# A change to a kernel

A Trainium2 kernel in raw Bass. Each change is traced through the code before it is run; then its result is given, and at the end why.

## The inputs

From the reference program:

~~~python
kernel_name = 'mk_cond_resid_d2_seqx_r8_1a7272'
~~~

The reference program's inputs, by name, type and shape:

~~~text
x: float32 [32, 32, 256]
cond_2048: float32 [32, 256]
L1_cond_ada_w: float32 [256, 1536]
L1_cond_ada_b: float32 [1536]
L1_cond_qkv_w: float32 [256, 6144]
L1_cond_qkv_b: float32 [6144]
L1_cond_out_w: float32 [2048, 256]
L1_cond_out_b: float32 [256]
L1_cond_ffn_w1: float32 [256, 1024]
L1_cond_ffn_b1: float32 [1024]
L1_cond_ffn_w2: float32 [1024, 256]
L1_cond_ffn_b2: float32 [256]
~~~

## The kernel

This version passes the check below. Parts that the changes do not touch are left out, as marked.

~~~python
from contextlib import ExitStack
import concourse.bass as bass
from concourse import mybir
F32 = mybir.dt.float32
F32R = mybir.dt.float32r
ALU = mybir.AluOpType
ACT = mybir.ActivationFunctionType
AX_X = mybir.AxisListType.X
P = 128
HALVES = 2
EPS = 1e-6
def cond_resid_block_kernel(nc, x, cond, ada_w, ada_b, qkv_w, qkv_b, out_w, out_b,
                            ffn_w1, ffn_b1, ffn_w2, ffn_b2, out):
    B, T, C = x.shape
    TOK = B * T
    CT = C // P
    INNER = out_w.shape[0]
    NH = INNER // P
    GH = 4
    NG = NH // GH
    HT = TOK // HALVES
    HB = B // HALVES
    TG = HT // P
    QB = P // T
    MLP = ffn_w1.shape[1]
    MT = MLP // P
    ADA = ada_w.shape[1] // P
    SCALE = float(P) ** -0.5
    PIECE = 512
    UNIT_BANKS = 2 * GH + TG
    assert T == 32 and HT == PIECE and GH * P == PIECE and CT == 2 and MT == 8
    B_QKV, B_ADA = 0, 3 * NH
    B_OUT = B_ADA + ADA
    B_F1 = B_OUT + CT
    B_F2 = B_F1 + MT
    NBIAS = B_F2 + CT
    SHIFT1, SCALE1, GATE1, SHIFT2, SCALE2, GATE2 = range(6)
    ADA1 = 2 * CT
    PE_LAGS = [[0] + list(range(6, 17)), [0] + list(range(6, 17)), [0] + list(range(6, 17))]
    DVE_LAGS = [[j for j in range(1, T) if j not in lags] for lags in PE_LAGS]
    ND = len(PE_LAGS[0]) * CT
    DVE_STEPS = [sum(CT * (len(d) + 1) for d in DVE_LAGS[:n]) for n in range(4)]
    CHUNKS = [(0, HT // 2), (HT // 2, HT // 2), (HT, HT)]
    NC = len(CHUNKS)
    NORMS = CHUNKS + [(0, HT), (HT, HT)]
    with ExitStack() as ctx:
        def sb(name, shape, dt=F32):
            return ctx.enter_context(nc.sbuf_tensor(name, shape, dt))
        def sem(name):
            return ctx.enter_context(nc.semaphore(name))
        x0 = sb("x0", [P, CT, TOK])
        xc = sb("xc", [P, CT, TOK])
        x1h = sb("x1h", [P, CT, TOK], F32R)
        x1l = sb("x1l", [P, CT, TOK], F32R)
        yacc = sb("yacc", [P, CT, TOK])
        raw = sb("raw", [P, 8 * PIECE])
        wh = sb("wh", [P, 8 * PIECE], F32R)
        wl = sb("wl", [P, 8 * PIECE], F32R)
        pool = sb("pool", [P, 16 * PIECE])
        pt = sb("pt", [P, HALVES, TG, GH, P])
        oh = sb("oh", [P, GH, HT], F32R)
        ol = sb("ol", [P, GH, HT], F32R)
        sd = sb("sd", [P, PIECE])
        pe_ = sb("pexp", [P, PIECE])
        pn = sb("pnorm", [P, PIECE])
# ... lines 66 to 69 left out
        bT = sb("bT", [P, NBIAS])
        condT = sb("condT", [P, CT, B])
        adaT = sb("adaT", [P, ADA, B])
        bg = sb("bg", [P, 3, GH])
# ... lines 74 to 79 left out
        with nc.sbuf_tensor("diag", [P, ND, P], F32) as diag, \
                nc.sbuf_tensor("adaw", [P, CT, ada_w.shape[1]], F32) as adaw:
# ... lines 82 to 86 left out
        v_sb = pool[:, 4096:8192].rearrange("p (s g n) -> p s g n", s=HALVES, g=TG)
        xtok = pool[:, 6144:8192].rearrange("p (n c) -> p n c", c=C)
        hf = q_sb
        sq2 = k_sb
        otok = v_sb
        banks = [ctx.enter_context(nc.psum_tensor(f"bank{i}", [P, 512], F32)) for i in range(8)]
        PB, S_BANK, OB, YB = banks[0:3], banks[3], banks[4:6], banks[6:8]
        s_x = [sem(f"x_chunk{n}_loaded") for n in range(NC)]
        s_row = [sem("cond_loaded"), sem("biases_loaded")]
        s_adaw = [sem("adaw_first_loaded"), sem("adaw_rest_loaded")]
        s_raw = [sem(f"raw_{n}_loaded") for n in ("q", "k", "v", "o")]
        s_const, s_id0, s_zero = sem("constants_set"), sem("ident_zeroed"), sem("pt_zeroed")
        s_condt, s_cond = sem("cond_transposed"), sem("cond_copied")
        s_bt, s_btc = sem("biases_transposed"), sem("biases_copied")
        s_bgfree, s_bg = sem("group_biases_free"), sem("group_biases_copied")
# ... lines 102 to 104 left out
        s_cpe, s_cdve = sem("conv_pe_done"), sem("conv_dve_steps")
# ... lines 106 to 111 left out
        s_proj, s_ev = sem("projections"), sem("projections_copied")
        s_s, s_mx, s_sd, s_e = sem("scores"), sem("score_max"), sem("scores_less_max"), sem("exps")
        s_sum, s_rc, s_pn, s_pt = sem("exp_sums"), sem("sum_recips"), sem("probs"), sem("probs_transposed")
        s_pv, s_ohi, s_olo = sem("attn_out"), sem("attn_out_high"), sem("attn_out_low")
        s_y, s_ya = sem("out_proj"), sem("out_proj_added")
        s_res, s_xs, s_gt = sem("residual_gated"), sem("residuals_summed"), sem("ffn_gated")
        s_f1, s_hf, s_hhi = sem("ffn_hidden"), sem("gelu_done"), sem("hidden_high")
# ... lines 119 to 122 left out
        def part(t, ct, span):
            return t[:, ct, span[0]:span[0] + span[1]]
        def half(t, ct, n):
            return part(t, ct, (n * HT, HT))
        def by_batch(ap):
            return ap.rearrange("p (b t) -> p b t", t=T)
        def ada(chunk, ct, span):
            b0, nb = span[0] // T, span[1] // T
            return adaT[:, CT * chunk + ct, b0:b0 + nb].unsqueeze(2).to_broadcast([P, nb, T])
        def ln_in(n, ct):
            return part(xc if n < NC else yacc, ct, NORMS[n])
        def ln_c(n, ct):
            return part(yacc if n < NC else x0, ct, NORMS[n])
        def ln_sq(n, ct):
            if n < NC:
                return part(x0, ct, NORMS[n])
            return half(x0, ct, 1) if n == NC else sq2[:, ct, :]
        CONV_BANKS = [PB[0:2], YB, OB]
        STAT_BANK = [S_BANK, S_BANK, PB[0], YB[0], OB[0]]
        RSTD_BANK = [S_BANK, S_BANK, PB[0], PB[0], OB[0]]
        x_v = x.rearrange("(n q) t c -> (q t) n c", q=QB)
        out_v = out.rearrange("(n q) t c -> (q t) n c", q=QB)
        qkv_v = qkv_w.rearrange("(k p) n -> p k n", p=P)
# ... lines 146 to 148 left out
            def load_x(n):
                t0, nt = CHUNKS[n][0] // P, CHUNKS[n][1] // P
                sp.dma_start(xtok[:, t0:t0 + nt, :], x_v[:, t0:t0 + nt, :]).then_inc(s_x[n], 16)
            def load_adaw(i, c0, c1):
                sp.dma_start(adaw[:, :, c0:c1], ada_w.rearrange("(k p) n -> p k n", p=P)[:, :, c0:c1])\
                    .then_inc(s_adaw[i], 16)
# ... lines 155 to 192 left out
        def _(g):
# ... lines 194 to 205 left out
            def low_parts(hg, pieces):
                for p in pieces:
                    cols = slice(PIECE * p, PIECE * (p + 1))
                    g.wait_ge(s_whi, hg * 8 + (p + 1))
                    g.tensor_tensor(wl[:, cols], raw[:, cols], wh[:, cols].bitcast(F32), ALU.subtract)\
                        .then_inc(s_wlo, 1)
            def rstd(n):
                nt = NORMS[n][1] // P
                g.wait_ge(s_ve, n + 1)
                g.tensor_tensor(rs[:, 0:nt], ve[:, 0:nt], mhalf[:, 0:nt], ALU.pow).then_inc(s_rs, 1)
            low_parts(0, range(0, 2))
            rstd(0)
            low_parts(0, range(2, 6))
            g.memset(pt[:, :, :, :, :], 0.0).then_inc(s_zero, 1)
            rstd(1)
            low_parts(0, range(6, 8))
            rstd(2)
# ... lines 223 to 230 left out
            def hidden_low(n, m):
                g.wait_ge(s_hhi, MT * n + m + 1)
                g.tensor_tensor(hl[:, m, :], hf[:, m % 4, :], hh[:, m, :].bitcast(F32), ALU.subtract)\
                    .then_inc(s_hlo[0], 1)
# ... lines 235 to 241 left out
        def _(a):
            a.dma_start(crow[:, :], cond).then_inc(s_row[0], 16)
            def high_parts(hg, pieces):
                first = isinstance(hg, int) and hg == 0
                for p in pieces:
                    cols = slice(PIECE * p, PIECE * (p + 1))
                    if p % 2 == 0:
                        a.wait_ge(s_raw[p // 2], hg * 16 + 16)
                        if not first:
                            if p < 6:
                                a.wait_ge(s_proj, hg * 24 - 8 + 4 * (p // 2))
                            else:
                                a.wait_ge(s_y, hg * 4)
                    a.activation(wh[:, cols], raw[:, cols], ACT.Copy).then_inc(s_whi, 1)
# ... lines 256 to 269 left out
            def group_biases(hg, first, count):
                if not (isinstance(hg, int) and hg == 0):
                    if first == 0:
                        a.wait_ge(s_ev, hg * 24)
                    else:
                        a.wait_ge(s_ohi, hg * 8)
                    a.sem_inc(s_bgfree, 1)
                if isinstance(hg, int) and hg == 0:
                    a.wait_ge(s_btc, 1)
                src = bT[:, B_QKV:B_QKV + 3 * NH].rearrange("p (w g h) -> p w g h", w=3, g=NG)
                a.activation(bg[:, first:first + count, :], src[:, first:first + count, bass.ds(hg, 1), :]
                             .rearrange("p w g h -> p w (g h)"), ACT.Copy).then_inc(s_bg, 1)
            def squares(n):
                for ct in range(CT):
                    a.wait_ge(s_xm, CT * n + ct + 1)
                    a.activation(ln_sq(n, ct), ln_c(n, ct), ACT.Square).then_inc(s_sq, 1)
            def x1_high(n):
                for ct in range(CT):
                    a.wait_ge(s_x1f, CT * n + ct + 1)
                    a.activation(part(x1h, ct, NORMS[n]), ln_c(n, ct), ACT.Copy).then_inc(s_hi, 1)
# ... lines 290 to 298 left out
            def evac(hg, u, j):
                a.wait_ge(s_proj, hg * 24 + (12 * u + j + 1))
                src = PB[j % 3][:, :]
                if j < 2 * GH:
                    dst = (q_sb if j < GH else k_sb)[:, j % GH, :]
                    a.activation(dst, src, ACT.Identity, bias=bg[:, j // GH, j % GH:j % GH + 1])\
                        .then_inc(s_ev, 1)
                else:
                    a.activation(v_sb[:, u, j - 2 * GH, :], src, ACT.Copy).then_inc(s_ev, 1)
            def evac_chunk(j):
# ... lines 309 to 318 left out
                else:
                    a.activation(v_sb[:, 0, t0 // P + i - 4, :], PB[j % 3][:, :], ACT.Copy).then_inc(s_ev, 1)
            def exps(hg, u):
                a.wait_ge(s_sd, hg * 2 + (u + 1))
                a.activation(pe_[:, :], sd[:, :], ACT.Exp, scale=SCALE).then_inc(s_e, 1)
            def o_high(hg, prev, heads):
                for h in heads:
                    a.wait_ge(s_pv, hg * 8 + (4 * prev + h + 1))
                    a.activation(oh[:, h, :], OB[h % 2][:, :], ACT.Identity,
                                 bias=bg[:, 2, h:h + 1]).then_inc(s_ohi, 1)
            def second_half(hg, last=False):
                for j in (5, 6, 7, 8):
                    evac(hg, 1, j)
                    if j == 5:
                        high_parts(hg + 1, range(0, 2))
                high_parts(hg + 1, range(2, 4))
                if last:
                    squares(3)
                evac(hg, 1, 9)
                exps(hg, 1)
                evac(hg, 1, 10)
                evac(hg, 1, 11)
                high_parts(hg + 1, range(4, 6))
            def group(hg, last=False):
                group_biases(hg, 0, 2)
                a.wait_ge(s_bg, hg * 2)
                for j in range(4):
                    evac(hg, 0, j)
                o_high(hg, -1, (0, 1))
                evac(hg, 0, 4)
                o_high(hg, -1, (2, 3))
                group_biases(hg, 2, 1)
                for j in (5, 6, 7, 8, 9):
                    evac(hg, 0, j)
                    if j == 7:
                        high_parts(hg, range(6, 8))
                exps(hg, 0)
                evac(hg, 0, 10)
                evac(hg, 0, 11)
                a.wait_ge(s_bg, hg * 2 + 1)
                for j in range(4):
                    evac(hg, 1, j)
                o_high(hg, 0, (0, 1))
                evac(hg, 1, 4)
                o_high(hg, 0, (2, 3))
                second_half(hg, last)
            a.wait_ge(s_bg, 1)
            for j in range(UNIT_BANKS):
# ... lines 367 to 370 left out
                    x1_high(1)
            high_parts(0, range(6, 8))
            exps(0, 0)
            squares(2)
            o_high(0, 0, range(0, 4))
            x1_high(2)
            for j in range(5):
                evac(0, 1, j)
            second_half(0)
            with a.Fori(1, NG - 1) as hg:
                group(hg)
            group(NG - 1, last=True)
            o_high(NG, -1, (0, 1, 2))
            x1_high(3)
            o_high(NG, -1, (3,))
            high_parts(NG, range(6, 8))
            def hidden(n, m):
                a.wait_ge(s_f1, MT * n + m + 1)
                if MT * n + m >= 4:
                    a.wait_ge(s_hlo[m % 2], (MT * n + m - 4) // 2 + 1)
                a.activation(hf[:, m % 4, :], PB[m % 3][:, :], ACT.Gelu,
                             bias=bT[:, B_F1 + m:B_F1 + m + 1]).then_inc(s_hf, 1)
                a.wait_ge(s_hf, MT * n + m + 1)
                a.activation(hh[:, m, :], hf[:, m % 4, :], ACT.Copy).then_inc(s_hhi, 1)
# ... lines 395 to 405 left out
        def _(v):
# ... lines 407 to 412 left out
            def conv(n, i0, i1):
                for i in range(i0, i1):
                    j = DVE_LAGS[n][i]
                    for ct in range(CT):
                        xs = by_batch(part(x0, ct, CHUNKS[n]))
                        acc = by_batch(part(xc, ct, CHUNKS[n]))
                        w = condT[:, ct, T - 1 - j:T - j]
                        if i == 0:
                            v.scalar_tensor_tensor(out=acc[:, :, j:], in0=xs[:, :, :T - j], scalar=w,
                                                   in1=xs[:, :, j:], op0=ALU.mult, op1=ALU.add).then_inc(s_cdve, 1)
                            v.tensor_copy(acc[:, :, 0:j], xs[:, :, 0:j]).then_inc(s_cdve, 1)
                        else:
                            v.wait_ge(s_cdve, DVE_STEPS[n] + (CT * (ct + 1) if i == 1 else CT * (i + 1) + ct - 1))
                            v.scalar_tensor_tensor(out=acc[:, :, j:], in0=xs[:, :, :T - j], scalar=w,
                                                   in1=acc[:, :, j:], op0=ALU.mult, op1=ALU.add).then_inc(s_cdve, 1)
            def conv_sum(n):
                nt = CHUNKS[n][1]
                v.wait_ge(s_cdve, DVE_STEPS[n + 1])
                for ct in range(CT):
                    v.wait_ge(s_cpe, CT * n + ct + 1)
                    acc = part(xc, ct, CHUNKS[n])
                    v.tensor_tensor(acc, acc, CONV_BANKS[n][ct][:, 0:nt], ALU.add).then_inc(s_in, 1)
            def centre(n):
                v.wait_ge(s_mean, n + 1)
                v.wait_ge(s_in, CT * (n + 1))
                for ct in range(CT):
                    v.tensor_tensor(ln_c(n, ct), ln_in(n, ct), STAT_BANK[n][:, 0:NORMS[n][1]], ALU.subtract)\
                        .then_inc(s_xm, 1)
            def scale_up(n):
                for ct in range(CT):
                    v.wait_ge(s_sq, CT * n + ct + 1)
                    c = by_batch(ln_c(n, ct))
                    v.tensor_tensor(c, c, ada(SCALE1 if n < NC else SCALE2, ct, NORMS[n]), ALU.mult)\
                        .then_inc(s_sc, 1)
            def var_eps(n):
                nt = NORMS[n][1] // P
                v.wait_ge(s_var, n + 1)
                v.tensor_scalar(ve[:, 0:nt], STAT_BANK[n][:, 0:nt], EPS, None, ALU.add).then_inc(s_ve, 1)
            def norm(n):
                v.wait_ge(s_rb, n + 1)
                v.wait_ge(s_sc, CT * (n + 1))
                for ct in range(CT):
                    v.tensor_tensor(ln_c(n, ct), ln_c(n, ct), RSTD_BANK[n][:, 0:NORMS[n][1]], ALU.mult)\
                        .then_inc(s_mod, 1)
            def shift(n):
                for ct in range(CT):
                    v.wait_ge(s_mod, CT * n + ct + 1)
                    c = by_batch(ln_c(n, ct))
                    v.tensor_tensor(c, c, ada(SHIFT1 if n < NC else SHIFT2, ct, NORMS[n]), ALU.add)\
                        .then_inc(s_x1f, 1)
            def x1_low(n):
                for ct in range(CT):
                    v.wait_ge(s_hi, CT * n + ct + 1)
                    v.tensor_tensor(part(x1l, ct, NORMS[n]), ln_c(n, ct),
                                    part(x1h, ct, NORMS[n]).bitcast(F32), ALU.subtract).then_inc(s_lo, 1)
            def modulation(m0, m1, bank_cols, scale, done):
                n = m1 - m0
                v.wait_ge(s_adap, 1 if m0 == 0 else 2)
                v.tensor_tensor(adaT[:, m0:m1, :], PB[2][:, 0:n * B].rearrange("p (m b) -> p m b", b=B),
                                bT[:, B_ADA + m0:B_ADA + m1].unsqueeze(2).to_broadcast([P, n, B]),
                                ALU.add).then_inc(s_adat, 1)
                v.wait_ge(s_adat, done + 1)
                sc = adaT[:, CT * scale:CT * (scale + 1), :]
                v.tensor_scalar(sc, sc, 1.0, None, ALU.add).then_inc(s_adat, 1)
                v.wait_ge(s_adat, done + 2)
            def softmax_front(hg, u):
                scores = S_BANK[:, :].rearrange("p (n k) -> p n k", k=T)
                v.wait_ge(s_s, hg * 2 + (u + 1))
                v.tensor_reduce(mx[:, :], scores, AX_X, ALU.max).then_inc(s_mx, 1)
                v.wait_ge(s_mx, hg * 2 + (u + 1))
                v.tensor_tensor(sd[:, :].rearrange("p (n k) -> p n k", k=T), scores,
                                mx[:, :].unsqueeze(2).to_broadcast([P, GH * TG, T]), ALU.subtract)\
                    .then_inc(s_sd, 1)
            def softmax_back(hg, u):
                e3 = pe_[:, :].rearrange("p (n k) -> p n k", k=T)
                v.wait_ge(s_e, hg * 2 + (u + 1))
                v.tensor_reduce(sm[:, :], e3, AX_X, ALU.add).then_inc(s_sum, 1)
                v.wait_ge(s_sum, hg * 2 + (u + 1))
                v.reciprocal(rc[:, :], sm[:, :]).then_inc(s_rc, 1)
                v.wait_ge(s_rc, hg * 2 + (u + 1))
                v.tensor_tensor(pn[:, :].rearrange("p (n k) -> p n k", k=T), e3,
                                rc[:, :].unsqueeze(2).to_broadcast([P, GH * TG, T]), ALU.mult)\
                    .then_inc(s_pn, 1)
                v.wait_ge(s_pn, hg * 2 + (u + 1))
                for b in range(QB):
                    rows_b = slice(T * b, T * (b + 1))
                    dst = pt[rows_b, u, :, :, T * b:T * (b + 1)].rearrange("p g h q -> p (g h) q")
                    v.transpose(dst, pn[rows_b, :].rearrange("p (n k) -> p n k", k=T)).then_inc(s_pt, 1)
            def o_low(hg, prev, heads):
                group = hg if prev >= 0 else hg - 1
                for h in heads:
                    v.wait_ge(s_ohi, hg * 8 + (4 * prev + h + 1))
                    v.scalar_tensor_tensor(out=ol[:, h, :], in0=OB[h % 2][:, :],
                                           scalar=bT[:, bass.ds(group * GH + (2 * NH + h), 1)],
                                           in1=oh[:, h, :].bitcast(F32), op0=ALU.add, op1=ALU.subtract)\
                        .then_inc(s_olo, 1)
            def add_y(hg, prev, first=False):
                hn = prev % 2
                for ct in range(CT):
                    v.wait_ge(s_y, hg * 4 + (2 * prev + ct + 1))
                    if first:
                        v.tensor_copy(half(yacc, ct, hn), YB[ct][:, :]).then_inc(s_ya, 1)
                    else:
                        v.wait_ge(s_ya, hg * 4 + (2 * prev + ct - 3))
                        v.tensor_tensor(half(yacc, ct, hn), half(yacc, ct, hn), YB[ct][:, :], ALU.add)\
                            .then_inc(s_ya, 1)
            def unit(hg, u, first_y=False):
                o_low(hg, u - 1, range(GH))
                add_y(hg, u - 1, first_y)
                softmax_front(hg, u)
                softmax_back(hg, u)
# ... lines 524 to 526 left out
            conv_sum(0)
            centre(0)
            v.wait_ge(s_btc, 1)
            modulation(0, ADA1, None, SCALE1, 0)
            v.wait_ge(s_xe[1], CT)
            conv(1, 0, 2)
            scale_up(0)
# ... lines 534 to 551 left out
            x1_low(1)
            conv(2, 5, len(DVE_LAGS[2]))
            softmax_front(0, 0)
            v.wait_ge(s_zero, 1)
            softmax_back(0, 0)
            conv_sum(2)
            centre(2)
            scale_up(2)
            o_low(0, 0, (0, 1))
            var_eps(2)
            o_low(0, 0, (2,))
            norm(2)
            shift(2)
            o_low(0, 0, (3,))
            x1_low(2)
            add_y(0, 0, first=True)
            modulation(ADA1, ADA, None, SCALE2, 2)
            softmax_front(0, 1)
            softmax_back(0, 1)
            unit(1, 0, first_y=True)
# ... lines 572 to 574 left out
                unit(hg, 1)
            unit(NG - 1, 0)
            def residual(n):
                span = NORMS[NC + n]
                for ct in range(CT):
                    v.wait_ge(s_ya, 2 * (2 * (NG - 1) + n) + ct + 1)
                    y = by_batch(half(yacc, ct, n))
                    v.scalar_tensor_tensor(out=y, in0=y, scalar=bT[:, B_OUT + ct:B_OUT + ct + 1],
                                           in1=ada(GATE1, ct, span), op0=ALU.add, op1=ALU.mult).then_inc(s_res, 1)
                for ct in range(CT):
                    v.wait_ge(s_res, CT * n + ct + 1)
                    v.tensor_tensor(half(yacc, ct, n), half(yacc, ct, n), half(xc, ct, n), ALU.add)\
                        .then_inc(s_in, 1)
            def residual_sum(n):
                for ct in range(CT):
                    v.wait_ge(s_in, CT * (NC + n) + ct + 1)
                    v.tensor_tensor(half(xc, ct, n), half(xc, ct, n), half(yacc, ct, n), ALU.add)\
                        .then_inc(s_xs, 1)
            o_low(NG - 1, 0, range(GH))
            add_y(NG - 1, 0)
            residual(0)
            centre(3)
            softmax_front(NG - 1, 1)
            scale_up(3)
            var_eps(3)
            softmax_back(NG - 1, 1)
            norm(3)
            o_low(NG, -1, (0, 1))
            shift(3)
            o_low(NG, -1, (2, 3))
            x1_low(3)
            add_y(NG, -1)
            residual(1)
            def hidden_low(n, m):
                v.wait_ge(s_hhi, MT * n + m + 1)
                v.tensor_tensor(hl[:, m, :], hf[:, m % 4, :], hh[:, m, :].bitcast(F32), ALU.subtract)\
                    .then_inc(s_hlo[1], 1)
# ... lines 612 to 633 left out
            def store_copy(n):
                v.wait_ge(s_ft, 2 * n + 1)
                v.tensor_copy(otok[:, 0, 2 * n, :], S_BANK[:, :]).then_inc(s_fe[0], 1)
# ... lines 637 to 645 left out
        def _(pe):
# ... lines 647 to 659 left out
            def conv(n, i0, i1):
                nt, last = CHUNKS[n][1], len(PE_LAGS[n]) - 1
                for i in range(i0, i1):
                    j = PE_LAGS[n][i]
                    for ct in range(CT):
                        if n == 0:
                            pe.wait_ge(s_diag[ct], i + 1)
                        xs = by_batch(part(x0, ct, CHUNKS[n]))
                        dst = by_batch(CONV_BANKS[n][ct][:, 0:nt])
                        m = pe.matmul(dst[:, :, j:], diag[:, CT * PE_LAGS[0].index(j) + ct, :], xs[:, :, :T - j],
                                      start=(i == 0), stop=(i == last))
                        if i == last:
                            m.then_inc(s_cpe, 1)
            def mean(n):
                pe.wait_ge(s_const, 2)
                pe.wait_ge(s_in, CT * (n + 1))
                for ct in range(CT):
                    m = pe.matmul(STAT_BANK[n][:, 0:NORMS[n][1]], ones[:, :], ln_in(n, ct),
                                  start=(ct == 0), stop=(ct == CT - 1))
                m.then_inc(s_mean, 1)
            def var(n):
                pe.wait_ge(s_sq, CT * (n + 1))
                for t in range(NORMS[n][1] // P):
                    for ct in range(CT):
                        m = pe.matmul(STAT_BANK[n][:, t:t + 1], ln_sq(n, ct)[:, t * P:(t + 1) * P], ones[:, 0:1],
                                      start=(ct == 0), stop=(ct == CT - 1))
                m.then_inc(s_var, 1)
            def spread(n):
                pe.wait_ge(s_rs, n + 1)
                for t in range(NORMS[n][1] // P):
                    m = pe.matmul(RSTD_BANK[n][:, t * P:(t + 1) * P], rs[:, t:t + 1].to_broadcast([P, P]),
                                  ident[:, :], start=True, stop=True)
                m.then_inc(s_rb, 1)
            def modulation(m0, m1):
                for i in range(m0, m1):
                    for kt in range(CT):
                        m = pe.matmul(PB[2][:, (i - m0) * B:(i - m0 + 1) * B], adaw[:, kt, i * P:(i + 1) * P],
                                      condT[:, kt, :], start=(kt == 0), stop=(kt == CT - 1))
                m.then_inc(s_adap, 1)
            pe.wait_ge(s_xe[0], CT)
# ... lines 700 to 709 left out
            mean(0)
            pe.wait_ge(s_adaw[0], 16)
            pe.wait_ge(s_btc, 1)
            modulation(0, ADA1)
            var(0)
            pe.wait_ge(s_xe[1], CT)
            pe.wait_ge(s_xe[2], CT)
# ... lines 717 to 732 left out
            def project(hg, u, js):
                toks = slice(u * HT, (u + 1) * HT)
                for j in js:
                    if j % GH == 0:
                        pe.wait_ge(s_wlo, hg * 8 + (2 * (j // GH) + 2))
                    pe.wait_ge(s_ev, hg * 24 + (12 * u + j - 2))
                    dst = PB[j % 3][:, :]
                    if j < 2 * GH:
                        for kt in range(CT):
                            c0 = 1024 * (j // GH) + PIECE * kt + P * (j % GH)
                            m = three(dst, slice(c0, c0 + P), (x1h[:, kt, toks], x1l[:, kt, toks]),
                                      kt == 0, kt == CT - 1)
                    else:
                        m = v_tile(dst, u * HT + P * (j - 2 * GH))
                    m.then_inc(s_proj, 1)
            def project_chunk(chunk, banks_of):
                t0, nt = CHUNKS[chunk]
                toks = slice(t0, t0 + nt)
                for i in banks_of:
                    j = 6 * chunk + i
                    if i % 2 == 0:
                        pe.wait_ge(s_wlo, i + 2)
                    if j >= 3:
                        pe.wait_ge(s_ev, j - 2)
                    if i < 4:
                        for h in range(2):
                            for kt in range(CT):
                                c0 = 1024 * (i // 2) + PIECE * kt + P * (2 * (i % 2) + h)
                                m = three(PB[j % 3][:, nt * h:nt * (h + 1)], slice(c0, c0 + P),
                                          (x1h[:, kt, toks], x1l[:, kt, toks]), kt == 0, kt == CT - 1)
                    else:
                        m = v_tile(PB[j % 3][:, :], t0 + P * (i - 4))
                    m.then_inc(s_proj, 1)
            def scores(hg, u):
                pe.wait_ge(s_ev, hg * 24 + (12 * u + (2 * GH if not (isinstance(hg, int) and hg + u == 0) else 10)))
                if not (isinstance(hg, int) and hg + u == 0):
                    pe.wait_ge(s_sd, hg * 2 + u)
                for h in range(GH):
                    for t in range(TG):
                        for b in range(QB):
                            c = t * P + b * T
                            m = pe.matmul(S_BANK[b * T:(b + 1) * T, (t * GH + h) * T:(t * GH + h + 1) * T],
                                          q_sb[:, h, c:c + T], k_sb[:, h, c:c + T], start=True, stop=True)
                m.then_inc(s_s, 1)
            def attend(hg, prev, h, first=False):
                hn = prev % 2
                if h == 0:
                    pe.wait_ge(s_pt, hg * 8 + (4 * prev + 4))
                    pe.wait_ge(s_ev, hg * 24 + (12 * prev + 12))
                if not (first and h < 2):
                    pe.wait_ge(s_olo, hg * 8 + (4 * prev + h - 1))
                for t in range(TG):
                    m = pe.matmul(OB[h % 2][:, t * P:(t + 1) * P], v_sb[:, hn, t, h * P:(h + 1) * P],
                                  pt[:, hn, t, h, :], start=True, stop=True)
                m.then_inc(s_pv, 1)
            def out_proj(hg, prev, h, first=False):
                pe.wait_ge(s_olo, hg * 8 + (4 * prev + h + 1))
                if h == 0:
                    pe.wait_ge(s_wlo, (hg if prev >= 0 else hg - 1) * 8 + 8)
                    if not first:
                        pe.wait_ge(s_ya, hg * 4 + 2 * prev)
                for ct in range(CT):
                    c0 = 3072 + C * h + P * ct
                    m = three(YB[ct][:, :], slice(c0, c0 + P), (oh[:, h, :], ol[:, h, :]), h == 0, h == GH - 1)
                    if h == GH - 1:
                        m.then_inc(s_y, 1)
            def unit(hg, u, last=False):
                project(hg, u, range(0, 4))
                attend(hg, u - 1, 0)
                attend(hg, u - 1, 1)
                project(hg, u, (4,))
                attend(hg, u - 1, 2)
                out_proj(hg, u - 1, 0)
                attend(hg, u - 1, 3)
                for h in (1, 2, 3):
                    out_proj(hg, u - 1, h)
                project(hg, u, (5, 6, 7, 8))
                if last:
                    mean(3)
                scores(hg, u)
                project(hg, u, (9, 10))
                if last:
                    var(3)
                project(hg, u, (11,))
# ... lines 817 to 827 left out
            project_chunk(1, range(0, 6))
            scores(0, 0)
            conv(2, 4, len(PE_LAGS[2]))
            mean(2)
            attend(0, 0, 0, True)
            attend(0, 0, 1, True)
            var(2)
            pe.wait_ge(s_adaw[1], 16)
            pe.wait_ge(s_ev, UNIT_BANKS)
            modulation(ADA1, ADA)
            attend(0, 0, 2, True)
            spread(2)
            out_proj(0, 0, 0, True)
            attend(0, 0, 3, True)
            for h in (1, 2, 3):
                out_proj(0, 0, h, True)
            pe.wait_ge(s_lo, CT * 3)
            project(0, 1, (0, 1))
            pe.wait_ge(s_adat, 4)
            project(0, 1, range(2, 9))
            scores(0, 1)
            project(0, 1, (9, 10, 11))
            with pe.Fori(1, NG - 1) as hg:
                unit(hg, 0)
                unit(hg, 1)
            unit(NG - 1, 0)
            unit(NG - 1, 1, last=True)
            pe.wait_ge(s_ev, 12 * 2 * NG)
            spread(3)
            for f, h in ((attend, 0), (attend, 1), (attend, 2), (out_proj, 0), (attend, 3),
                         (out_proj, 1), (out_proj, 2), (out_proj, 3)):
                f(NG, -1, h)
            def ffn1(n, tiles):
                if 0 in tiles:
                    pe.wait_ge(s_lo, CT * (NC + n + 1))
                    pe.wait_ge(s_wlo, 8 * NG + 4)
                toks = slice(n * HT, (n + 1) * HT)
                for i in tiles:
                    if i >= 3 or n:
                        pe.wait_ge(s_hf, MT * n + max(i - 2, 0))
                    for kt in range(CT):
                        c0 = MLP * kt + P * i
                        m = three(PB[i % 3][:, :], slice(c0, c0 + P), (x1h[:, kt, toks], x1l[:, kt, toks]),
                                  kt == 0, kt == CT - 1)
                    m.then_inc(s_f1, 1)
# ... lines 873 to 906 left out
_INS = ['x', 'cond_2048', 'L1_cond_ada_w', 'L1_cond_ada_b', 'L1_cond_qkv_w', 'L1_cond_qkv_b', 'L1_cond_out_w',
        'L1_cond_out_b', 'L1_cond_ffn_w1', 'L1_cond_ffn_b1', 'L1_cond_ffn_w2', 'L1_cond_ffn_b2']
_OUTS = [((32, 32, 256), 'float32')]
def kernel(**inputs):
# ... lines 911 to 916 left out
    for name in _INS:
        a = _np.ascontiguousarray(inputs[name])
        arrays[f"in_{name}_dram"] = a
        args.append(nc.dram_tensor(f"in_{name}_dram", a.shape, _mybir.dt.from_np(a.dtype), kind="ExternalInput").ap())
    for i, (shape, dtype) in enumerate(_OUTS):
        dt = _mybir.dt.from_np(_np.dtype(dtype))
        args.append(nc.dram_tensor(f"out_{i}_dram", shape, dt, kind="ExternalOutput").ap())
# ... lines 924 to 928 left out
~~~

## The check

Each version is built for the chip and then run in the instruction-level simulator with its race detector on. The run must end, and the outputs must be finite and agree with the reference within bounds. A version can fail by a data race, a semaphore race, a deadlock, NaN or inf, wrong values, a read of memory that it has not written, or a refusal by the build. The simulator fills memory that was never written with NaN and refuses most reads of bytes that still belong to an earlier tile.

## Change 1, to the kernel above

~~~diff
--- before.py
+++ after.py
@@ -57,7 +57,8 @@
         wh = sb("wh", [P, 8 * PIECE], F32R)
         wl = sb("wl", [P, 8 * PIECE], F32R)
         pool = sb("pool", [P, 16 * PIECE])
-        pt = sb("pt", [P, HALVES, TG, GH, P])
+        pt = sb("pt", [P, HALVES, TG, GH, T])
+        of = sb("of", [P, GH, HT])
         oh = sb("oh", [P, GH, HT], F32R)
         ol = sb("ol", [P, GH, HT], F32R)
         sd = sb("sd", [P, PIECE])
@@ -89,13 +90,20 @@
         hf = q_sb
         sq2 = k_sb
         otok = v_sb
-        banks = [ctx.enter_context(nc.psum_tensor(f"bank{i}", [P, 512], F32)) for i in range(8)]
+        psum = ctx.enter_context(nc.psum_tensor("psum", [P, 8, 512], F32))
+        banks = [psum[:, i, :] for i in range(8)]
         PB, S_BANK, OB, YB = banks[0:3], banks[3], banks[4:6], banks[6:8]
+        def attn_banks(edge):
+            return psum[:, 0:4, :] if edge else psum[:, 4:8, :]
+        def attn_head(edge, h):
+            return attn_banks(edge)[:, :, P * h:P * (h + 1)]
+        def by_group(ap):
+            return ap.rearrange("p (b r) -> p b r", b=QB)
         s_x = [sem(f"x_chunk{n}_loaded") for n in range(NC)]
         s_row = [sem("cond_loaded"), sem("biases_loaded")]
         s_adaw = [sem("adaw_first_loaded"), sem("adaw_rest_loaded")]
         s_raw = [sem(f"raw_{n}_loaded") for n in ("q", "k", "v", "o")]
-        s_const, s_id0, s_zero = sem("constants_set"), sem("ident_zeroed"), sem("pt_zeroed")
+        s_const, s_id0 = sem("constants_set"), sem("ident_zeroed")
         s_condt, s_cond = sem("cond_transposed"), sem("cond_copied")
         s_bt, s_btc = sem("biases_transposed"), sem("biases_copied")
         s_bgfree, s_bg = sem("group_biases_free"), sem("group_biases_copied")
@@ -112,7 +120,8 @@
         s_proj, s_ev = sem("projections"), sem("projections_copied")
         s_s, s_mx, s_sd, s_e = sem("scores"), sem("score_max"), sem("scores_less_max"), sem("exps")
         s_sum, s_rc, s_pn, s_pt = sem("exp_sums"), sem("sum_recips"), sem("probs"), sem("probs_transposed")
-        s_pv, s_ohi, s_olo = sem("attn_out"), sem("attn_out_high"), sem("attn_out_low")
+        s_pv, s_of = sem("attn_out"), sem("attn_out_copied")
+        s_ohi, s_olo = sem("attn_out_high"), sem("attn_out_low")
         s_y, s_ya = sem("out_proj"), sem("out_proj_added")
         s_res, s_xs, s_gt = sem("residual_gated"), sem("residuals_summed"), sem("ffn_gated")
         s_f1, s_hf, s_hhi = sem("ffn_hidden"), sem("gelu_done"), sem("hidden_high")
@@ -138,8 +147,8 @@
                 return part(x0, ct, NORMS[n])
             return half(x0, ct, 1) if n == NC else sq2[:, ct, :]
         CONV_BANKS = [PB[0:2], YB, OB]
-        STAT_BANK = [S_BANK, S_BANK, PB[0], YB[0], OB[0]]
-        RSTD_BANK = [S_BANK, S_BANK, PB[0], PB[0], OB[0]]
+        STAT_BANK = [S_BANK, S_BANK, OB[0], YB[0], OB[0]]
+        RSTD_BANK = [S_BANK, S_BANK, OB[0], OB[0], OB[0]]
         x_v = x.rearrange("(n q) t c -> (q t) n c", q=QB)
         out_v = out.rearrange("(n q) t c -> (q t) n c", q=QB)
         qkv_v = qkv_w.rearrange("(k p) n -> p k n", p=P)
@@ -216,7 +225,6 @@
             low_parts(0, range(0, 2))
             rstd(0)
             low_parts(0, range(2, 6))
-            g.memset(pt[:, :, :, :, :], 0.0).then_inc(s_zero, 1)
             rstd(1)
             low_parts(0, range(6, 8))
             rstd(2)
@@ -272,7 +280,7 @@
                     if first == 0:
                         a.wait_ge(s_ev, hg * 24)
                     else:
-                        a.wait_ge(s_ohi, hg * 8)
+                        a.wait_ge(s_of, hg * 8)
                     a.sem_inc(s_bgfree, 1)
                 if isinstance(hg, int) and hg == 0:
                     a.wait_ge(s_btc, 1)
@@ -321,21 +329,22 @@
             def exps(hg, u):
                 a.wait_ge(s_sd, hg * 2 + (u + 1))
                 a.activation(pe_[:, :], sd[:, :], ACT.Exp, scale=SCALE).then_inc(s_e, 1)
-            def o_high(hg, prev, heads):
+            def o_copy(hg, prev, heads, edge=False):
                 for h in heads:
-                    a.wait_ge(s_pv, hg * 8 + (4 * prev + h + 1))
-                    a.activation(oh[:, h, :], OB[h % 2][:, :], ACT.Identity,
-                                 bias=bg[:, 2, h:h + 1]).then_inc(s_ohi, 1)
+                    a.wait_ge(s_pv, hg * 2 + (prev + 1))
+                    a.activation(by_group(of[:, h, :]), attn_head(edge, h), ACT.Identity,
+                                 bias=bg[:, 2, h:h + 1]).then_inc(s_of, 1)
             def second_half(hg, last=False):
-                for j in (5, 6, 7, 8):
+                for j in (5, 6, 7):
                     evac(hg, 1, j)
                     if j == 5:
                         high_parts(hg + 1, range(0, 2))
                 high_parts(hg + 1, range(2, 4))
+                evac(hg, 1, 8)
+                exps(hg, 1)
+                evac(hg, 1, 9)
                 if last:
                     squares(3)
-                evac(hg, 1, 9)
-                exps(hg, 1)
                 evac(hg, 1, 10)
                 evac(hg, 1, 11)
                 high_parts(hg + 1, range(4, 6))
@@ -344,23 +353,23 @@
                 a.wait_ge(s_bg, hg * 2)
                 for j in range(4):
                     evac(hg, 0, j)
-                o_high(hg, -1, (0, 1))
+                o_copy(hg, -1, (0, 1))
                 evac(hg, 0, 4)
-                o_high(hg, -1, (2, 3))
+                o_copy(hg, -1, (2, 3))
                 group_biases(hg, 2, 1)
-                for j in (5, 6, 7, 8, 9):
+                for j in (5, 6, 7):
                     evac(hg, 0, j)
-                    if j == 7:
-                        high_parts(hg, range(6, 8))
+                high_parts(hg, range(6, 8))
+                evac(hg, 0, 8)
                 exps(hg, 0)
-                evac(hg, 0, 10)
-                evac(hg, 0, 11)
+                for j in (9, 10, 11):
+                    evac(hg, 0, j)
                 a.wait_ge(s_bg, hg * 2 + 1)
                 for j in range(4):
                     evac(hg, 1, j)
-                o_high(hg, 0, (0, 1))
+                o_copy(hg, 0, (0, 1))
                 evac(hg, 1, 4)
-                o_high(hg, 0, (2, 3))
+                o_copy(hg, 0, (2, 3))
                 second_half(hg, last)
             a.wait_ge(s_bg, 1)
             for j in range(UNIT_BANKS):
@@ -371,8 +380,9 @@
                     x1_high(1)
             high_parts(0, range(6, 8))
             exps(0, 0)
+            o_copy(0, 0, (0, 1), edge=True)
             squares(2)
-            o_high(0, 0, range(0, 4))
+            o_copy(0, 0, (2, 3), edge=True)
             x1_high(2)
             for j in range(5):
                 evac(0, 1, j)
@@ -380,9 +390,8 @@
             with a.Fori(1, NG - 1) as hg:
                 group(hg)
             group(NG - 1, last=True)
-            o_high(NG, -1, (0, 1, 2))
+            o_copy(NG, -1, range(GH), edge=True)
             x1_high(3)
-            o_high(NG, -1, (3,))
             high_parts(NG, range(6, 8))
             def hidden(n, m):
                 a.wait_ge(s_f1, MT * n + m + 1)
@@ -422,7 +431,7 @@
                                                    in1=xs[:, :, j:], op0=ALU.mult, op1=ALU.add).then_inc(s_cdve, 1)
                             v.tensor_copy(acc[:, :, 0:j], xs[:, :, 0:j]).then_inc(s_cdve, 1)
                         else:
-                            v.wait_ge(s_cdve, DVE_STEPS[n] + (CT * (ct + 1) if i == 1 else CT * (i + 1) + ct - 1))
+                            v.wait_ge(s_cdve, DVE_STEPS[n] + (2 * (ct + 1) if i == 1 else CT * i + ct + 1))
                             v.scalar_tensor_tensor(out=acc[:, :, j:], in0=xs[:, :, :T - j], scalar=w,
                                                    in1=acc[:, :, j:], op0=ALU.mult, op1=ALU.add).then_inc(s_cdve, 1)
             def conv_sum(n):
@@ -465,10 +474,10 @@
                     v.wait_ge(s_hi, CT * n + ct + 1)
                     v.tensor_tensor(part(x1l, ct, NORMS[n]), ln_c(n, ct),
                                     part(x1h, ct, NORMS[n]).bitcast(F32), ALU.subtract).then_inc(s_lo, 1)
-            def modulation(m0, m1, bank_cols, scale, done):
+            def modulation(m0, m1, bank, scale, done):
                 n = m1 - m0
                 v.wait_ge(s_adap, 1 if m0 == 0 else 2)
-                v.tensor_tensor(adaT[:, m0:m1, :], PB[2][:, 0:n * B].rearrange("p (m b) -> p m b", b=B),
+                v.tensor_tensor(adaT[:, m0:m1, :], bank[:, 0:n * B].rearrange("p (m b) -> p m b", b=B),
                                 bT[:, B_ADA + m0:B_ADA + m1].unsqueeze(2).to_broadcast([P, n, B]),
                                 ALU.add).then_inc(s_adat, 1)
                 v.wait_ge(s_adat, done + 1)
@@ -494,17 +503,14 @@
                                 rc[:, :].unsqueeze(2).to_broadcast([P, GH * TG, T]), ALU.mult)\
                     .then_inc(s_pn, 1)
                 v.wait_ge(s_pn, hg * 2 + (u + 1))
-                for b in range(QB):
-                    rows_b = slice(T * b, T * (b + 1))
-                    dst = pt[rows_b, u, :, :, T * b:T * (b + 1)].rearrange("p g h q -> p (g h) q")
-                    v.transpose(dst, pn[rows_b, :].rearrange("p (n k) -> p n k", k=T)).then_inc(s_pt, 1)
-            def o_low(hg, prev, heads):
-                group = hg if prev >= 0 else hg - 1
+                v.transpose(pt[:, u, :, :, :].rearrange("p g h q -> p (g h) q"),
+                            pn[:, :].rearrange("p (n k) -> p n k", k=T)).then_inc(s_pt, 1)
+            def o_parts(hg, prev, heads):
                 for h in heads:
+                    v.wait_ge(s_of, hg * 8 + (4 * prev + h + 1))
+                    v.tensor_copy(oh[:, h, :], of[:, h, :]).then_inc(s_ohi, 1)
                     v.wait_ge(s_ohi, hg * 8 + (4 * prev + h + 1))
-                    v.scalar_tensor_tensor(out=ol[:, h, :], in0=OB[h % 2][:, :],
-                                           scalar=bT[:, bass.ds(group * GH + (2 * NH + h), 1)],
-                                           in1=oh[:, h, :].bitcast(F32), op0=ALU.add, op1=ALU.subtract)\
+                    v.tensor_tensor(ol[:, h, :], of[:, h, :], oh[:, h, :].bitcast(F32), ALU.subtract)\
                         .then_inc(s_olo, 1)
             def add_y(hg, prev, first=False):
                 hn = prev % 2
@@ -517,7 +523,7 @@
                         v.tensor_tensor(half(yacc, ct, hn), half(yacc, ct, hn), YB[ct][:, :], ALU.add)\
                             .then_inc(s_ya, 1)
             def unit(hg, u, first_y=False):
-                o_low(hg, u - 1, range(GH))
+                o_parts(hg, u - 1, range(GH))
                 add_y(hg, u - 1, first_y)
                 softmax_front(hg, u)
                 softmax_back(hg, u)
@@ -527,7 +533,7 @@
             conv_sum(0)
             centre(0)
             v.wait_ge(s_btc, 1)
-            modulation(0, ADA1, None, SCALE1, 0)
+            modulation(0, ADA1, PB[2], SCALE1, 0)
             v.wait_ge(s_xe[1], CT)
             conv(1, 0, 2)
             scale_up(0)
@@ -552,20 +558,18 @@
             x1_low(1)
             conv(2, 5, len(DVE_LAGS[2]))
             softmax_front(0, 0)
-            v.wait_ge(s_zero, 1)
             softmax_back(0, 0)
             conv_sum(2)
             centre(2)
+            o_parts(0, 0, (0, 1))
             scale_up(2)
-            o_low(0, 0, (0, 1))
+            o_parts(0, 0, (2, 3))
             var_eps(2)
-            o_low(0, 0, (2,))
             norm(2)
             shift(2)
-            o_low(0, 0, (3,))
             x1_low(2)
             add_y(0, 0, first=True)
-            modulation(ADA1, ADA, None, SCALE2, 2)
+            modulation(ADA1, ADA, OB[1], SCALE2, 2)
             softmax_front(0, 1)
             softmax_back(0, 1)
             unit(1, 0, first_y=True)
@@ -575,33 +579,39 @@
                 unit(hg, 1)
             unit(NG - 1, 0)
             def residual(n):
-                span = NORMS[NC + n]
                 for ct in range(CT):
                     v.wait_ge(s_ya, 2 * (2 * (NG - 1) + n) + ct + 1)
-                    y = by_batch(half(yacc, ct, n))
-                    v.scalar_tensor_tensor(out=y, in0=y, scalar=bT[:, B_OUT + ct:B_OUT + ct + 1],
-                                           in1=ada(GATE1, ct, span), op0=ALU.add, op1=ALU.mult).then_inc(s_res, 1)
+                    gate = adaT[:, CT * GATE1 + ct, n * HB:(n + 1) * HB].rearrange("p (t b) -> p b t", b=QB)
+                    dst = half(x0, ct, n).rearrange("p (t b q) -> p b t q", b=QB, q=T)
+                    y = half(yacc, ct, n).rearrange("p (b t q) -> p b t q", b=QB, q=T)
+                    for b in range(QB):
+                        m = v.scalar_tensor_tensor(out=dst[:, b], in0=y[:, b],
+                                                   scalar=bT[:, B_OUT + ct:B_OUT + ct + 1],
+                                                   in1=gate[:, b].unsqueeze(2).to_broadcast([P, TG, T]),
+                                                   op0=ALU.add, op1=ALU.mult)
+                    m.then_inc(s_res, 1)
                 for ct in range(CT):
                     v.wait_ge(s_res, CT * n + ct + 1)
-                    v.tensor_tensor(half(yacc, ct, n), half(yacc, ct, n), half(xc, ct, n), ALU.add)\
+                    v.tensor_tensor(half(yacc, ct, n), half(x0, ct, n), half(xc, ct, n), ALU.add)\
                         .then_inc(s_in, 1)
             def residual_sum(n):
                 for ct in range(CT):
                     v.wait_ge(s_in, CT * (NC + n) + ct + 1)
                     v.tensor_tensor(half(xc, ct, n), half(xc, ct, n), half(yacc, ct, n), ALU.add)\
                         .then_inc(s_xs, 1)
-            o_low(NG - 1, 0, range(GH))
+            o_parts(NG - 1, 0, range(GH))
             add_y(NG - 1, 0)
             residual(0)
+            softmax_front(NG - 1, 1)
             centre(3)
-            softmax_front(NG - 1, 1)
+            softmax_back(NG - 1, 1)
             scale_up(3)
             var_eps(3)
-            softmax_back(NG - 1, 1)
+            o_parts(NG, -1, (0,))
             norm(3)
-            o_low(NG, -1, (0, 1))
+            o_parts(NG, -1, (1,))
             shift(3)
-            o_low(NG, -1, (2, 3))
+            o_parts(NG, -1, (2, 3))
             x1_low(3)
             add_y(NG, -1)
             residual(1)
@@ -690,10 +700,10 @@
                     m = pe.matmul(RSTD_BANK[n][:, t * P:(t + 1) * P], rs[:, t:t + 1].to_broadcast([P, P]),
                                   ident[:, :], start=True, stop=True)
                 m.then_inc(s_rb, 1)
-            def modulation(m0, m1):
+            def modulation(m0, m1, bank):
                 for i in range(m0, m1):
                     for kt in range(CT):
-                        m = pe.matmul(PB[2][:, (i - m0) * B:(i - m0 + 1) * B], adaw[:, kt, i * P:(i + 1) * P],
+                        m = pe.matmul(bank[:, (i - m0) * B:(i - m0 + 1) * B], adaw[:, kt, i * P:(i + 1) * P],
                                       condT[:, kt, :], start=(kt == 0), stop=(kt == CT - 1))
                 m.then_inc(s_adap, 1)
             pe.wait_ge(s_xe[0], CT)
@@ -710,7 +720,7 @@
             mean(0)
             pe.wait_ge(s_adaw[0], 16)
             pe.wait_ge(s_btc, 1)
-            modulation(0, ADA1)
+            modulation(0, ADA1, PB[2])
             var(0)
             pe.wait_ge(s_xe[1], CT)
             pe.wait_ge(s_xe[2], CT)
@@ -774,19 +784,24 @@
                             m = pe.matmul(S_BANK[b * T:(b + 1) * T, (t * GH + h) * T:(t * GH + h + 1) * T],
                                           q_sb[:, h, c:c + T], k_sb[:, h, c:c + T], start=True, stop=True)
                 m.then_inc(s_s, 1)
-            def attend(hg, prev, h, first=False):
+            def attend(hg, prev, edge=False, first=False):
                 hn = prev % 2
-                if h == 0:
-                    pe.wait_ge(s_pt, hg * 8 + (4 * prev + 4))
-                    pe.wait_ge(s_ev, hg * 24 + (12 * prev + 12))
-                if not (first and h < 2):
-                    pe.wait_ge(s_olo, hg * 8 + (4 * prev + h - 1))
-                for t in range(TG):
-                    m = pe.matmul(OB[h % 2][:, t * P:(t + 1) * P], v_sb[:, hn, t, h * P:(h + 1) * P],
-                                  pt[:, hn, t, h, :], start=True, stop=True)
+                pe.wait_ge(s_pt, hg * 2 + (prev + 1))
+                pe.wait_ge(s_ev, hg * 24 + (12 * prev + 12))
+                if not first:
+                    pe.wait_ge(s_ya, hg * 4 + 2 * prev)
+                dst = attn_banks(edge)
+                for h in range(GH):
+                    for t in range(TG):
+                        for b in range(QB):
+                            keys, c0 = slice(b * T, (b + 1) * T), h * P + t * T
+                            m = pe.matmul(dst[:, b, c0:c0 + T], v_sb[keys, hn, t, h * P:(h + 1) * P],
+                                          pt[keys, hn, t, h, :], start=True, stop=True)
                 m.then_inc(s_pv, 1)
-            def out_proj(hg, prev, h, first=False):
+            def out_proj(hg, prev, h, edge=False, first=False):
                 pe.wait_ge(s_olo, hg * 8 + (4 * prev + h + 1))
+                if h == 0 and not edge:
+                    pe.wait_ge(s_of, hg * 8 + (4 * prev + GH))
                 if h == 0:
                     pe.wait_ge(s_wlo, (hg if prev >= 0 else hg - 1) * 8 + 8)
                     if not first:
@@ -798,18 +813,14 @@
                         m.then_inc(s_y, 1)
             def unit(hg, u, last=False):
                 project(hg, u, range(0, 4))
-                attend(hg, u - 1, 0)
-                attend(hg, u - 1, 1)
-                project(hg, u, (4,))
-                attend(hg, u - 1, 2)
-                out_proj(hg, u - 1, 0)
-                attend(hg, u - 1, 3)
-                for h in (1, 2, 3):
+                attend(hg, u - 1)
+                project(hg, u, range(4, 8))
+                for h in range(GH):
                     out_proj(hg, u - 1, h)
-                project(hg, u, (5, 6, 7, 8))
+                scores(hg, u)
+                project(hg, u, (8,))
                 if last:
                     mean(3)
-                scores(hg, u)
                 project(hg, u, (9, 10))
                 if last:
                     var(3)
@@ -828,25 +839,22 @@
             project_chunk(1, range(0, 6))
             scores(0, 0)
             conv(2, 4, len(PE_LAGS[2]))
+            attend(0, 0, edge=True, first=True)
             mean(2)
-            attend(0, 0, 0, True)
-            attend(0, 0, 1, True)
+            pe.wait_ge(s_adaw[1], 16)
+            modulation(ADA1, ADA, OB[1])
             var(2)
-            pe.wait_ge(s_adaw[1], 16)
-            pe.wait_ge(s_ev, UNIT_BANKS)
-            modulation(ADA1, ADA)
-            attend(0, 0, 2, True)
+            out_proj(0, 0, 0, edge=True, first=True)
+            out_proj(0, 0, 1, edge=True, first=True)
             spread(2)
-            out_proj(0, 0, 0, True)
-            attend(0, 0, 3, True)
-            for h in (1, 2, 3):
-                out_proj(0, 0, h, True)
+            out_proj(0, 0, 2, edge=True, first=True)
+            out_proj(0, 0, 3, edge=True, first=True)
             pe.wait_ge(s_lo, CT * 3)
-            project(0, 1, (0, 1))
+            pe.wait_ge(s_olo, GH)
+            project(0, 1, range(0, 8))
+            scores(0, 1)
+            project(0, 1, range(8, 12))
             pe.wait_ge(s_adat, 4)
-            project(0, 1, range(2, 9))
-            scores(0, 1)
-            project(0, 1, (9, 10, 11))
             with pe.Fori(1, NG - 1) as hg:
                 unit(hg, 0)
                 unit(hg, 1)
@@ -854,9 +862,9 @@
             unit(NG - 1, 1, last=True)
             pe.wait_ge(s_ev, 12 * 2 * NG)
             spread(3)
-            for f, h in ((attend, 0), (attend, 1), (attend, 2), (out_proj, 0), (attend, 3),
-                         (out_proj, 1), (out_proj, 2), (out_proj, 3)):
-                f(NG, -1, h)
+            attend(NG, -1, edge=True)
+            for h in range(GH):
+                out_proj(NG, -1, h, edge=True)
             def ffn1(n, tiles):
                 if 0 in tiles:
                     pe.wait_ge(s_lo, CT * (NC + n + 1))
~~~

### Trace

1. Hunks in order.
   - `pt` becomes [P,2,4,4,32], and `of` [P,4,512] is new.
   - The eight banks become one tensor `psum`, with views `attn_banks` and `attn_head`.
   - `s_zero` and the memset of `pt` go, and `s_of` is new.
   - STAT_BANK[2], RSTD_BANK[2] and RSTD_BANK[3] move to OB[0].
   - `group_biases` waits on `s_of`.
   - `o_high` becomes `o_copy`, and the ACT order changes.
   - The DVE `conv` wait is reworded, and `modulation` takes a bank (OB[1] the second time).
   - One transpose replaces four, and `o_low` becomes `o_parts`.
   - `residual` writes x0 through a permutation, and the DVE tail is reordered.
   - PE `attend` uses 32-row matmuls over four banks, `out_proj` waits on `s_of`, and the unit, first unit and tail are reordered.

2. Space. `pt` falls from 16 KiB to 4 KiB per partition and `of` adds 8 KiB, so SBUF shrinks. `psum` is 8 × 2 KiB, exactly the eight banks held before. `banks[i]` is a one-bank slice with the same shape.

3. `conv` wait. The old form for i ≥ 2 is 2(i+1)+ct−1 = 2i+ct+1, and the new form is CT*i+ct+1 with CT = 2. For i = 1 both give 2(ct+1). Nothing changes.

4. Transpose. Does one call on 128 partitions produce the needed blocks? The Trainium skill's VectorE page says the transpose works in independent 32×32 blocks. Therefore pt[32b+k, u, t, h, q] = pn[32b+q, (t h), k]. The destination `p (g h) q` is contiguous, and every byte that `attend` reads is written, so the removed zeros are not needed. `s_pt` now rises by 1 per unit: attend(0,0) waits for 1, attend(1,-1) for 2 and attend(NG,-1) for 2NG.

5. Operands of `attend`. `v_sb[keys, ...]` and `pt[keys, ...]` both start at partition 32b, giving K = 32, M = 128, N = 32. The TensorE page allows row starts of 0/32/64/96. Row tile b writes only `dst[:, b, ...]`, so different row tiles never share a bank, which is the hazard on the PSUM page. Each product has start=True and stop=True with no accumulation, so a cleared bit in that bank harms nothing.

6. Token order. Column h*128 + t*32 + q of bank b goes to `of[:, h, b*128+t*32+q]`, so the order is (b t q) instead of (t b q). `oh`, `ol`, YB and yacc keep that order through all groups. In `residual`, y is read as `(b t q)` and dst as `(t b q)`, and gate batch t*4+b comes from `"p (t b) -> p b t"`. All three slices are [P,4,32], so the order is restored before xc is added.

7. x0 as the residual target. residual(0) writes half 0, whose conv and norm uses ended long before `s_ya`. residual(1) writes half 1, which held the squares of norm 3. It follows add_y(NG,-1), which waits on `s_y`, issued by PE after var(3). Only the last of four stores carries `s_res`; the PSUM page calls the VectorE queue strict FIFO, so the last increment covers the earlier three. centre(3) rewrites half 0 after `s_in` ≥ 8, past the add that reads it.

8. First edge. attend(0,0) writes PB and S_BANK. `s_ev` ≥ 12 frees PB, and `s_pt` ≥ 1 follows the softmax reads of S_BANK. mean(2) writes OB[0] after `s_in` ≥ 6, which also means conv_sum(2) has read OB[1], so modulation there is free. spread(2) waits on `s_rs` ≥ 3, after var_eps. project(0,1) overwrites PB only after `s_olo` ≥ 4, which implies all four o_copy reads; scores(0,1) is behind the same wait.

9. Into the loop. attend(1,-1) writes OB and YB. `s_ya` ≥ 4−2 = 2 frees YB, `s_lo` ≥ 6 frees OB[0] from norm(2), and `s_adat` ≥ 4 frees OB[1]. out_proj(1,-1,0) waits `s_of` ≥ 8−4+4 = 8. Two earlier units give exactly 8 copies, so YB is overwritten only after every head has been read. For a middle hg, the attend of unit u waits for the previous add_y, which follows the previous out_proj and its `s_of` wait.

10. `of`, `oh`, `ol`. The next o_copy follows attend, whose `s_ya` wait follows the previous o_parts on DVE. The next o_parts follows add_y, whose `s_y` wait ends the PE reads of `oh`/`ol`. The read of `oh` for `ol` waits on `s_ohi`, now raised by DVE itself: 1 to 4 for unit one, 8hg at the end of unit(hg,0)'s call. `of` already holds the bias, so dropping the bT scalar keeps the value. DVE writes F32R here as it does for x1l.

11. Biases. o_copy(hg,-1) reads old bg[2], and `group_biases(hg, 2, 1)` waits `s_of` ≥ 8hg before replacing it. The new o_copy(hg,0) follows `s_bg` ≥ 2hg+1.

12. Deadlock, start. ACT runs exps, o_copy(0,1), squares(2), o_copy(2,3). DVE runs softmax, conv_sum(2), centre(2), o_parts(0,1), scale_up, o_parts(2,3), var_eps. PE runs attend, mean(2), modulation, var(2), out_proj 0 and 1, spread(2). Each waits on something issued earlier elsewhere: o_copy on attend, centre on mean, squares on centre, var on squares, spread on var_eps. No cycle appears.

13. Deadlock, loop. project 7 needs five evacs, and ACT gives evac 4 after o_copy(0,1), which needs only attend. High pieces 2 and 3 need `s_proj` hg*24+20, met by j = 7 of u = 1. High pieces 6 and 7 need `s_y` 4hg, met by out_proj(hg,-1) before scores. exps follows evac 8, and PE issues scores before project 8.

14. Tail. mean(3) waits residual(0), which DVE runs before softmax_front(NG-1,1); scores is already issued. squares(3) after evac 9 meets centre(3), then var(3), then project 11. spread(3) writes OB[0], freed by the earlier `s_of` wait, and precedes the edge attend that feeds o_parts(NG,-1,(0,)). YB[0] is overwritten by out_proj after `s_rs` implied the var_eps read. ffn1's `s_lo` ≥ 8 follows the last o_parts, hence the PB reads.

15. Lines left out: load_group, three, v_tile, ffn2 and the rest of the Pool order are not judged. The changed names in the printed code are all consistently replaced.

16. Forecast. No fault was found. The riskiest new access is out_proj accumulating into YB banks that just held attention output; `pe.wait_ge(s_of, hg * 8 + (4 * prev + GH))` closes it. Remaining risk lies in builder handling of the 32-row operands and the multi-bank read, the latter permitted by the Trainium skill's advanced-details page. The version is expected to pass.

Verdict before the run: it passes the check (chance of passing: 83 in 100).

### Result

The version passed the check.

## Why change 1 passed

A near version failed with a data race:

~~~text
PsumBankConflict: PSUM bank conflict (core 0): DVE READ(psum) and the earlier Activation READ(psum) both use PSUM bank 0, partitions 0-31, and nothing orders them: the earlier instruction is Activation instruction #58 and engine DVE is only synchronized with Activation instructions through #57.
Prior Instruction I-358 : ACT Activation wait:S[attn_out]>=1 out=[dt.float32r@oh_set+512:[[2048, 128], [1, 512]]] in=[dt.float32@psum_set+128:[[4096, 128], [512, 4], [1, 128]], dt.float32@bg_set+9:[[12, 128], [1, 1]], 1, 0] func=ActivationFunctionType.Identity  update:S[attn_out_high]++1
[cut]
~~~

From that version to this one (the hunks that bear on the fault; 11 others are left out):

~~~diff
--- before.py
+++ after.py
@@ -59,4 +59,5 @@
         pool = sb("pool", [P, 16 * PIECE])
         pt = sb("pt", [P, HALVES, TG, GH, T])
+        of = sb("of", [P, GH, HT])
         oh = sb("oh", [P, GH, HT], F32R)
         ol = sb("ol", [P, GH, HT], F32R)
@@ -328,9 +330,9 @@
                 a.wait_ge(s_sd, hg * 2 + (u + 1))
                 a.activation(pe_[:, :], sd[:, :], ACT.Exp, scale=SCALE).then_inc(s_e, 1)
-            def o_high(hg, prev, heads, edge=False):
+            def o_copy(hg, prev, heads, edge=False):
                 for h in heads:
                     a.wait_ge(s_pv, hg * 2 + (prev + 1))
-                    a.activation(by_group(oh[:, h, :]), attn_head(edge, h), ACT.Identity,
-                                 bias=bg[:, 2, h:h + 1]).then_inc(s_ohi, 1)
+                    a.activation(by_group(of[:, h, :]), attn_head(edge, h), ACT.Identity,
+                                 bias=bg[:, 2, h:h + 1]).then_inc(s_of, 1)
             def second_half(hg, last=False):
                 for j in (5, 6, 7):
@@ -504,12 +506,10 @@
                 v.transpose(pt[:, u, :, :, :].rearrange("p g h q -> p (g h) q"),
                             pn[:, :].rearrange("p (n k) -> p n k", k=T)).then_inc(s_pt, 1)
-            def o_low(hg, prev, heads, edge=False):
-                group = hg if prev >= 0 else hg - 1
+            def o_parts(hg, prev, heads):
                 for h in heads:
+                    v.wait_ge(s_of, hg * 8 + (4 * prev + h + 1))
+                    v.tensor_copy(oh[:, h, :], of[:, h, :]).then_inc(s_ohi, 1)
                     v.wait_ge(s_ohi, hg * 8 + (4 * prev + h + 1))
-                    v.scalar_tensor_tensor(out=by_group(ol[:, h, :]), in0=attn_head(edge, h),
-                                           scalar=bT[:, bass.ds(group * GH + (2 * NH + h), 1)],
-                                           in1=by_group(oh[:, h, :].bitcast(F32)), op0=ALU.add,
-                                           op1=ALU.subtract)\
+                    v.tensor_tensor(ol[:, h, :], of[:, h, :], oh[:, h, :].bitcast(F32), ALU.subtract)\
                         .then_inc(s_olo, 1)
             def add_y(hg, prev, first=False):
@@ -801,5 +800,7 @@
                 m.then_inc(s_pv, 1)
             def out_proj(hg, prev, h, edge=False, first=False):
-                pe.wait_ge(s_olo, hg * 8 + (4 * prev + (h + 1 if edge else GH)))
+                pe.wait_ge(s_olo, hg * 8 + (4 * prev + h + 1))
+                if h == 0 and not edge:
+                    pe.wait_ge(s_of, hg * 8 + (4 * prev + GH))
                 if h == 0:
                     pe.wait_ge(s_wlo, (hg if prev >= 0 else hg - 1) * 8 + 8)
~~~

The fragile place is the new layout of the attention output. `attn_head(edge, h)` is `attn_banks(edge)[:, :, P * h:P * (h + 1)]`, so every head lies in all four banks, and ordering heads apart no longer orders banks apart.

The passing version lets one engine read it. ACT copies each head with its bias into `of`, and DVE makes both parts from SBUF: `v.tensor_copy(oh[:, h, :], of[:, h, :])`, then the subtraction from `of`.

In the near version `o_low` read `in0=attn_head(edge, h)` itself. Its message names a DVE read and ACT instruction I-358, which reads `psum_set+128` with `[512, 4]`: head 1, banks 0 to 3. DVE was synchronized only through #57. The cut message does not name the DVE instruction; it is likely `o_low` of head 0, whose `s_ohi` wait covers only ACT's first copy.

The original kernel's `OB[h % 2]` put adjacent heads in different banks, and PE waited on `s_olo` before reusing one.

Before YB is overwritten, `pe.wait_ge(s_of, hg * 8 + (4 * prev + GH))` requires all four copies.

The deciding rule comes from the message, and the Trainium skill's PSUM page agrees: ScalarE and VectorE reads of one bank and quadrant collide, even at disjoint columns.

On a chip. No chip run of this version is shown, and a pass in the simulator leaves that open.

The trace in hindsight. The forecast was right. The deciding steps are 9, with the `s_of` wait, and 10, where DVE works from `of`. The trace never asked whether ACT and DVE could read one bank together, although each head covers four banks; steps 8 and 10 only imply the answer, through the moved OB banks and the reads of `of`. Recounted: `s_of` is 8 at out_proj(1,-1,0), `s_ya` is 2 at attend(1,-1), and `s_lo` is 8 before ffn1. Step 15 set the left-out lines aside. The pass settles, for the build and the simulator only, the doubts in step 16 about the 32-row operands and the multi-bank read.

To carry over. When a change spreads each head or tile over several PSUM banks, list every engine that reads or writes each bank and find a wait between each pair, because per-head semaphores that used to separate banks then separate only columns.
